# A change to a kernel

A Trainium2 kernel in Tile for eight cores. Each change is traced through the code before it is run; then its result is given, and at the end why.

## The inputs

From the reference program:

~~~python
kernel_name = 'mk_rec_standalone_d1_rec_r8_55eb64'
_drawn_inputs = setup_float32
def setup_float32(seed: int=0):
    np.random.seed(seed)
    _w = jnp.asarray
    def _rec_inputs():
        import jax
        import jax.numpy as jnp
        _rk = jax.random.key(0)
        r_x = -0.000849101 + 1.0004 * jax.random.normal(jax.random.fold_in(_rk, 1), (512, 39, 16), jnp.float32)
        return r_x
    r_x = _rec_inputs()
    def _L0_rec_setup():
        import jax, jax.numpy as jnp
        import numpy as np
        LAYER_SIZES = [128, 128, 128]
        F0 = 39
        D = 16
        B = 256
        key = jax.random.key(0)
        ks = jax.random.split(key, 4)
        field_nums = [F0, LAYER_SIZES[0] // 2, LAYER_SIZES[1] // 2]
        x = jax.random.normal(ks[0], (B, F0, D), dtype=jnp.float32)
        W0 = jax.random.normal(ks[1], (F0 * field_nums[0], LAYER_SIZES[0]), dtype=jnp.float32) * 0.05
        W1 = jax.random.normal(ks[2], (F0 * field_nums[1], LAYER_SIZES[1]), dtype=jnp.float32) * 0.05
        W2 = jax.random.normal(ks[3], (F0 * field_nums[2], LAYER_SIZES[2]), dtype=jnp.float32) * 0.05
        b0 = jnp.zeros((LAYER_SIZES[0],), jnp.float32)
        b1 = jnp.zeros((LAYER_SIZES[1],), jnp.float32)
        b2 = jnp.zeros((LAYER_SIZES[2],), jnp.float32)
        return {'x': x, 'W0': W0, 'W1': W1, 'W2': W2, 'b0': b0, 'b1': b1, 'b2': b2}
    _L0_rec_all = _L0_rec_setup()
    _L0_rec_in = {k: v for k, v in _L0_rec_all.items() if k in ('W0', 'W1', 'W2', 'b0', 'b1', 'b2')}
    del _L0_rec_all
    return {'r_x': r_x, 'L0_rec_W0': _L0_rec_in['W0'], 'L0_rec_W1': _L0_rec_in['W1'], 'L0_rec_W2': _L0_rec_in['W2'], 'L0_rec_b0': _L0_rec_in['b0'], 'L0_rec_b1': _L0_rec_in['b1'], 'L0_rec_b2': _L0_rec_in['b2']}
def setup_float32(seed=0):
    import zlib
    import numpy as np
    out = dict(_drawn_inputs(seed))
    spreads = {'L0_rec_b0': (0.0, 0.308), 'L0_rec_b1': (0.0, 0.481), 'L0_rec_b2': (0.0, 0.486)}
    factors = {}
    for name, (base, spread) in spreads.items():
        noise = np.random.default_rng([zlib.crc32(name.encode()), seed]).standard_normal(out[name].shape)
        drawn = base * np.exp(spread * noise) if base else spread * noise
        out[name] = jnp.asarray(drawn.astype(out[name].dtype))
    for name, factor in factors.items():
        out[name] = (out[name] * factor).astype(out[name].dtype)
    return out
def setup_inputs():
    return {k: jnp.asarray(v).astype(jnp.bfloat16) for k, v in setup_float32(0).items()}
~~~

## The kernel

This version passes the check below.

~~~python
from contextlib import ExitStack
import concourse.bass as bass
from concourse import mybir
BF = mybir.dt.bfloat16
F32 = mybir.dt.float32
ALU = mybir.AluOpType
ACTF = mybir.ActivationFunctionType
ENG = mybir.EngineType
def input_shard_spec():
    return {"r_x": (("core_a", "core_b", "hbm"), None, None)}
def dram(src, offset, dims):
    return bass.AP(tensor=src.tensor, offset=src.offset + offset, ap=[list(d) for d in dims])
def kernel(tc, ins, outs):
    nc = tc.nc
    x, W0, W1, W2 = (ins[k][:] for k in ("r_x", "L0_rec_W0", "L0_rec_W1", "L0_rec_W2"))
    biases = [ins[f"L0_rec_b{i}"][:] for i in range(3)]
    out = outs[0][:]
    engines = {ENG.PE, ENG.Activation, ENG.DVE, ENG.Pool, ENG.SP}
    with (
        tc.sbuf_pool(name="const", bufs=1) as cp,
        tc.tile_pool(name="dram", bufs=1, space=bass.MemoryType.DRAM) as dp,
        tc.sbuf_pool(name="zp", bufs=10) as zp,
        tc.sbuf_pool(name="xbp", bufs=6) as xbp,
        tc.sbuf_pool(name="rp", bufs=4) as rp,
        tc.psum_pool(name="acc", bufs=2) as accp,
        tc.psum_pool(name="sel", bufs=5) as selp,
        tc.psum_pool(name="ds", bufs=1) as dsp,
        tc.manual_schedule(engines=engines),
        ExitStack() as stack,
    ):
        R0 = 128
        P0 = 119
        LO = [0, 40, 72, 96, 112, 120]
        XO = 89
        xT = cp.tile([128, 1024], BF, name="xT")
        xv = x.rearrange("b f d -> f b d")
        WA = cp.tile([128, 8, 128], BF, name="WA")
        WB = cp.tile([128, 8, 128], BF, name="WB")
        def load_x(c):
            nc.sync.dma_start(
                out=xT[XO:128, 512 * c : 512 * c + 512].rearrange("f (b d) -> f b d", d=16),
                in_=xv[:, 32 - 32 * c : 64 - 32 * c, :],
            )
        def load_a(F):
            n, J = (40 - 8 * F, 8) if F < 4 else (7, 7)
            nc.sync.dma_start(
                out=WA[LO[F] : LO[F] + n, 0:J, :],
                in_=dram(W0, 320 * F * R0, [[R0, n], [39 * R0, J], [1, R0]]),
            )
        def load_b(F):
            n = 31 - 8 * F
            nc.gpsimd.dma_start(
                out=WB[LO[F] + 8 : LO[F] + 8 + n, :, :].rearrange("p j s -> p (j s)"),
                in_=dram(W0, (320 * F + 312) * R0, [[39 * R0, n], [1, 8 * R0]]),
            )
        JD = 6
        xD = dp.tile([40, 512], BF, name="xD")
        XD = cp.tile([128, JD, 512], BF, name="XD")
        def load_xd(eng, F):
            n = 40 - 8 * F if F < 4 else 7
            eng.dma_start(
                out=XD[LO[F] : LO[F] + n, :, :].rearrange("p j n -> p (j n)"),
                in_=dram(xD[:], 8 * F * 512, [[0, n], [1, JD * 512]]),
            )
        load_x(0)
        nc.sync.dma_start(
            out=xD[:].rearrange("f (b d) -> f b d", d=16), in_=dram(x, 0, [[16, 40], [624, 32], [1, 16]])
        )
        load_a(0)
        load_a(1)
        nc.scalar.preload_act_table(ACTF.Relu)
        warm = cp.tile([128, 512], BF, name="warm")
        nc.vector.memset(WB[:], 0.0)
        nc.vector.memset(warm[:], 0.0)
        nc.vector.memset(xT[0:XO, :], 0.0)
        Ie = cp.tile([128, 40], BF, name="Ie")
        nc.gpsimd.memset(Ie[:], 0.0)
        nc.gpsimd.affine_select(
            out=Ie[:], in_=Ie[:], compare_op=ALU.not_equal, fill=1.0, base=-XO,
            pattern=[[-1, 40]], channel_multiplier=1,
        )
        nc.gpsimd.memset(WA[96:P0, 7, :], 0.0)
        bt = cp.tile([128, 3], BF, name="bt")
        def load_bias(eng, i):
            eng.dma_start(out=bt[:, i : i + 1], in_=biases[i].unsqueeze(1))
        for F in (2, 3, 4):
            load_a(F)
        for F in range(4):
            load_b(F)
        Dall = cp.tile([128, 6, 128], BF, name="Dall")
        EX = cp.tile([128, 120], BF, name="EX")
        E2 = cp.tile([128, 8, 120], BF, name="E2")
        for F in range(5):
            nc.vector.tensor_copy(EX[:, LO[F] : LO[F + 1]], Ie[:, 8 * F : 40])
        for F in range(5):
            copy = nc.scalar.copy if F < 2 else nc.vector.tensor_copy
            n = 40 - 8 * F
            copy(E2[:, :, LO[F] : LO[F] + n], Ie[:, 8 * F : 8 * F + 8].unsqueeze(2).broadcast_to([128, 8, n]))
        for i in range(2):
            nc.scalar.copy(Dall[:, 3 * i : 3 * i + 3, :].rearrange("p a b -> p (a b)"), warm[:, 0:384])
        load_xd(nc.gpsimd, 0)
        load_xd(nc.gpsimd, 1)
        load_bias(nc.gpsimd, 0)
        load_xd(nc.sync, 2)
        load_x(1)
        load_xd(nc.sync, 3)
        load_xd(nc.sync, 4)
        I = cp.tile([128, 128], BF, name="I")
        SH = cp.tile([128, 2, 128], BF, name="SH")
        def constants():
            nc.gpsimd.memset(I[:], 0.0)
            nc.gpsimd.affine_select(
                out=I[:], in_=I[:], compare_op=ALU.not_equal, fill=1.0, base=0,
                pattern=[[-1, 128]], channel_multiplier=1,
            )
            for q in range(2):
                nc.gpsimd.tensor_copy(
                    SH[:, q, :].rearrange("p (f g) -> p f g", f=4),
                    I[:].rearrange("p (g q) -> p q g", q=2)[:, q : q + 1, 0:32].broadcast_to([128, 4, 32]),
                )
        xb = cp.tile([128, 10, 1024], BF, name="xb")
        W1s = cp.tile([128, 10, 2, 128], BF, name="W1s")
        W2s = cp.tile([128, 10, 2, 128], BF, name="W2s")
        Ws = [None, W1s, W2s]
        def load_xb(t, c0=0, c1=2):
            n = 4 if t < 9 else 3
            N = 512 * (c1 - c0)
            nc.sync.dma_start(
                out=xb[0 : 32 * n, t, 512 * c0 : 512 * c1],
                in_=xT[XO + 4 * t : XO + 4 * t + n, 512 * c0 : 512 * c1].unsqueeze(1).broadcast_to([n, 32, N]),
            )
        def load_w(l, src, t0, t1):
            if t1 < 10:
                nc.sync.dma_start(
                    out=Ws[l][:, t0:t1, :, :].rearrange("p t q s -> p t (q s)"),
                    in_=src[256 * t0 : 256 * t1, :].rearrange("(t p q) s -> p t (q s)", p=128, q=2),
                )
            else:
                nc.sync.dma_start(
                    out=Ws[l][0:96, 9, :, :].rearrange("p q s -> p (q s)"),
                    in_=src[2304:2496, :].rearrange("(p q) s -> p (q s)", q=2),
                )
        def load_w2():
            for q in range(2):
                for fs in range(4):
                    T = 10 if fs < 3 else 9
                    nc.sync.dma_start(
                        out=W2s[32 * fs : 32 * fs + 32, 0:T, q, :],
                        in_=dram(W2, (64 * fs + 32 * q) * R0, [[R0, 32], [256 * R0, T], [1, R0]]),
                    )
        load_xb(0, 0, 1)
        load_xb(1, 0, 1)
        load_w(1, W1, 0, 3)
        load_xb(2, 0, 1)
        load_xb(9)
        load_w(1, W1, 9, 10)
        load_xb(3, 0, 1)
        load_xb(4, 0, 1)
        load_w(1, W1, 3, 9)
        for t in range(5, 9):
            load_xb(t)
        for t in range(5):
            load_xb(t, 1, 2)
        every = cp.tile([32, 8, 512], BF, name="every")
        slots = [every[:, :, 0:384], every[:, :, 384:512]]
        mine = [cp.tile([32, n], BF, name=f"mine{n}") for n in (384, 128)]
        dum = dsp.tile([128, 512], F32, name="dum", bufs=1)
        def dummy(n, cols=512):
            for _ in range(n):
                nc.tensor.matmul(dum[:, 0:cols], lhsT=warm[:, 0:128], rhs=warm[:, 0:cols], start=True, stop=True)
        XA = cp.tile([128, 2, 512], BF, name="XA")
        Wf = cp.tile([128, 8, 128], BF, name="Wf")
        acc, R, H = {}, {}, {}
        def sel(c, w):
            p = selp.tile([128, 512], F32, name="selps")
            nc.tensor.matmul(p[0:P0, :], lhsT=w, rhs=xT[:, 512 * c : 512 * c + 512], start=True, stop=True)
            return p
        def xa(c):
            copy = nc.vector.tensor_copy if c == 0 else nc.scalar.copy
            copy(XA[0:P0, c, :], sel(c, EX[:, 0:P0])[0:P0, :])
        POOL = ((0, 0), (0, 4))
        DIRECT = ((0, 2), (0, 5))
        ORDER = [[2, 1, 0, 5, 3, 6, 4, 7], [0, 1, 2, 3, 4, 5, 6, 7]]
        Z0 = {}
        SRC = {}
        def sel0(c, j):
            SRC[c, j] = sel(c, E2[:, j, 0:P0])
        def src0(c, j):
            if c == 1 and j < JD:
                SRC[c, j] = XD[:, j, :]
                return
            if (c, j) not in SRC:
                sel0(c, j)
            p = SRC[c, j]
            if (c, j) not in DIRECT:
                SRC[c, j] = xbp.tile([128, 512], BF, name="xs")
                nc.scalar.copy(SRC[c, j][0:P0, :], p[0:P0, :])
        def mul0(c, j):
            z = zp.tile([128, 512], BF, name="z0", bufs=16)
            eng = nc.gpsimd if (c, j) in POOL else nc.vector
            eng.tensor_tensor(out=z[0:P0, :], in0=SRC[c, j][0:P0, :], in1=XA[0:P0, c, :], op=ALU.mult)
            Z0[c, j] = z
        def z0(c, j):
            src0(c, j)
            mul0(c, j)
        def mm0(c, k):
            if k == 0:
                acc[0, c] = accp.tile([128, 512], F32, name="acc")
            j = ORDER[c][k]
            nc.tensor.matmul(acc[0, c][:], lhsT=Wf[0:P0, j, :], rhs=Z0[c, j][0:P0, :], start=k == 0, stop=k == 7)
        def fold(j0, j1):
            nc.vector.tensor_tensor(out=Wf[0:P0, j0:j1, :], in0=WA[0:P0, j0:j1, :], in1=WB[0:P0, j0:j1, :], op=ALU.add)
        def relu(l, c):
            r = rp.tile([128, 512], BF, name="R")
            nc.scalar.activation(r[:], acc[l, c][:], ACTF.Relu, bias=bt[:, l : l + 1])
            R[l, c] = r
        def repl(l, c):
            h = rp.tile([128, 2, 512], BF, name="H")
            for q in range(2):
                if l == 0 and (c == 0 or q == 0):
                    p = selp.tile([128, 512], F32, name="selps")
                    nc.tensor.matmul(p[:], lhsT=SH[:, q, :], rhs=R[l, c][:], start=True, stop=True)
                    nc.scalar.copy(h[:, q, :], p[:])
                    continue
                for fs in range(4):
                    dst = h[32 * fs : 32 * fs + 32, q, :]
                    if l == 1 and (q == 0 or (c == 0 and fs < 2)):
                        ch = slice(32 * q, 32 * q + 32)
                        nc.scalar.activation(dst, acc[l, c][ch, :], ACTF.Relu, bias=bt[ch, l : l + 1])
                    else:
                        nc.sync.dma_start(out=dst, in_=R[l, c][32:64, :] if l == 1 else R[l, c][q : 64 : 2, :])
            H[l, c] = h
        D = {(l, c): Dall[:, 2 * l + c, 0:32] for l in range(3) for c in range(2)}
        def dsum_pool(l, c):
            src = R[l, c][:].rearrange("p (b d) -> p b d", d=16)
            for w in (8, 4, 2, 1):
                if w > 1:
                    t = rp.tile([128, 32, w], F32, name=f"ds{w}", bufs=2)
                    dst = t[:]
                else:
                    dst = D[l, c].unsqueeze(2)
                nc.gpsimd.tensor_tensor(out=dst, in0=src[:, :, 0:w], in1=src[:, :, w : 2 * w], op=ALU.add)
                src = dst
        def zpool(l, c):
            z = zp.tile([96, 2, 512], BF, name="zq", bufs=3)
            for q in range(2):
                nc.gpsimd.tensor_tensor(
                    out=z[:, q, :], in0=xb[0:96, 9, 512 * c : 512 * c + 512], in1=H[l - 1, c][0:96, q, :], op=ALU.mult,
                )
            return z
        def zgroup(l, c, t0, T, q0, Q):
            z = zp.tile([128, 4, 512], BF, name="z")
            zv = z[:, 0 : T * Q, :].rearrange("p (t q) n -> p t q n", q=Q)
            nc.vector.tensor_tensor(
                out=zv,
                in0=xb[:, t0 : t0 + T, 512 * c : 512 * c + 512].unsqueeze(2).broadcast_to([128, T, Q, 512]),
                in1=H[l - 1, c][:, q0 : q0 + Q, :].unsqueeze(1).broadcast_to([128, T, Q, 512]),
                op=ALU.mult,
            )
            return zv
        def dview(a):
            return a.rearrange("p (b d) -> p b d", d=16)
        SPLIT = (0, 9, 14, 16)
        def mmgroup(l, c, zv, t0, T, q0, Q, start, stop, lo=0, hi=16):
            at = (l, c) if lo == 0 else (l, c, lo)
            n = zv.shape[0]
            for u in range(T):
                for q in range(Q):
                    nc.tensor.matmul(
                        acc[at][:, 0 : 32 * (hi - lo)], lhsT=Ws[l][0:n, t0 + u, q0 + q, :],
                        rhs=dview(zv[:, u, q, :])[:, :, lo:hi],
                        start=start and u == 0 and q == 0, stop=stop and u == T - 1 and q == Q - 1,
                    )
        ORDERS = {
            (1, 0): [(0, 2, 0, 1), (0, 2, 1, 1), (2, 1, 0, 1)] + [(t, 1, 0, 2) for t in range(3, 9)],
            (1, 1): [(5, 1, 0, 1), (6, 3, 0, 1), (0, 3, 0, 1), (3, 2, 0, 1), (0, 3, 1, 1), (3, 3, 1, 1), (6, 2, 1, 1)],
            (2, 0): [(0, 4, 0, 1), (4, 4, 0, 1), (0, 4, 1, 1), (4, 4, 1, 1), (8, 1, 0, 2)],
            (2, 1): [(0, 4, 0, 1), (4, 4, 0, 1), (0, 4, 1, 1), (4, 2, 1, 1), (6, 2, 1, 1), (8, 1, 0, 2)],
        }
        POOLED = {(1, 0): (1, 1), (1, 1): (3, 4), (2, 0): (3, 3), (2, 1): (0, 1)}
        EXTRA = {(1, 0): ((2, 1),), (1, 1): ((8, 1),)}
        def zextra(l, c, t, q):
            z = zp.tile([128, 1, 1, 512], BF, name="ze", bufs=2)
            nc.gpsimd.tensor_tensor(
                out=z[:, 0, 0, :], in0=xb[:, t, 512 * c : 512 * c + 512], in1=H[l - 1, c][:, q, :], op=ALU.mult
            )
            return z[:]
        def layer(l, c, hooks, mid=None):
            acc[l, c] = accp.tile([128, 512], F32, name="acc")
            final = (l, c) == (2, 1)
            hi = SPLIT[1] if final else 16
            for lo in SPLIT[1:3] if final else ():
                acc[l, c, lo] = selp.tile([128, 512], F32, name="selps")
            zq = zpool(l, c)[:].unsqueeze(1)
            ze = [(t, q, zextra(l, c, t, q)) for t, q in EXTRA.get((l, c), ())]
            groups = ORDERS[l, c]
            n = len(groups)
            zs = {}
            for gi, g in enumerate(groups):
                if gi not in zs:
                    zs[gi] = zgroup(l, c, *g)
                if gi == 0 and mid:
                    zs[1] = zgroup(l, c, *groups[1])
                    mid()
                mmgroup(l, c, zs[gi], *g, gi == 0, gi == n - 1, 0, hi)
                if final:
                    for at in ((), (0,), (1,), (2,), (3,), ())[gi]:
                        mmgroup(l, c, zs[at], *groups[at], at == 0, False, *SPLIT[1:3])
                if gi in hooks:
                    hooks[gi]()
                for q in range(2):
                    if gi == POOLED[l, c][q]:
                        mmgroup(l, c, zq[:, :, q : q + 1, :], 9, 1, q, 1, False, False, 0, hi)
                if gi == n - 2:
                    for t, q, z in ze:
                        mmgroup(l, c, z, t, 1, q, 1, False, False)
            for lo, hi in zip(SPLIT[1:], SPLIT[2:]) if final else ():
                for gi, g in enumerate(groups):
                    if lo > SPLIT[1] or gi > 3:
                        mmgroup(l, c, zs[gi], *g, gi == 0, False, lo, hi)
                mmgroup(l, c, zq, 9, 1, 0, 2, False, True, lo, hi)
        dummy(3)
        xa(0)
        src0(0, 1)
        src0(0, 2)
        mul0(0, 2)
        mul0(0, 1)
        src0(0, 0)
        mul0(0, 0)
        src0(0, 4)
        mul0(0, 4)
        fold(0, 4)
        src0(0, 3)
        src0(0, 5)
        fold(4, 8)
        mul0(0, 5)
        mul0(0, 3)
        constants()
        z0(0, 6)
        z0(0, 7)
        mm0(0, 0)
        mm0(0, 1)
        xa(1)
        for k in range(2, 8):
            mm0(0, k)
        relu(0, 0)
        sel0(1, 6)
        sel0(1, 7)
        load_bias(nc.gpsimd, 1)
        cc = stack.enter_context(
            tc.collective(replica_groups=[list(range(8))], shared_outs=slots, sems=2)
        )
        for j in range(6):
            z0(1, j)
        for k in range(2):
            mm0(1, k)
        repl(0, 0)
        for k in range(2, 6):
            mm0(1, k)
        src0(1, 6)
        src0(1, 7)
        def mid0():
            mul0(1, 6)
            mul0(1, 7)
        def rest1():
            mm0(1, 6)
            mm0(1, 7)
            hook(0, 1)()
            dsum_pool(0, 0)
        def rest3():
            repl(0, 1)
            load_bias(nc.sync, 2)
            load_w2()
        def hook(l, c):
            def f():
                relu(l, c)
                if l == 1:
                    repl(l, c)
                dsum_pool(l, c)
            return f
        def tr(c, l):
            cols = (64 * l, 64 * l + 64) if l < 2 else (128, 256)
            rhs = I[:, 64:128] if l < 2 else I[:]
            nc.tensor.matmul(tps[:, c, cols[0] : cols[1]], lhsT=Dall[:, 2 * l + c, :], rhs=rhs, start=True, stop=True)
        layer(1, 0, {1: rest1, 3: rest3}, mid0)
        layer(1, 1, {0: hook(1, 0)})
        tps = dum[:].rearrange("p (c s) -> p c s", c=2)
        layer(2, 0, {0: hook(1, 1)})
        rows = out.rearrange("(r p) f -> p r f", p=64)
        def send(i):
            inc = cc.remote_dma_broadcast_einops(
                slots[i], mine[i][:], remote_sem=cc.sems[i], repeat="R p f -> S p R f"
            )
            cc.wait_inc(cc.sems[i], inc, acquire=[slots[i]])
        def early():
            for c, l in ((0, 0), (0, 1), (1, 0), (1, 1)):
                tr(c, l)
            nc.scalar.copy(mine[0][:, 256:384], tps[0:32, 1, 0:128])
        def finish0():
            tr(0, 2)
            nc.scalar.copy(mine[0][:, 0:256], tps[0:32, 0, :])
            send(0)
            nc.sync.dma_start(out=rows[32:64, :, :], in_=every[:, :, 0:256])
        layer(2, 1, {0: hook(2, 0), 1: early, 3: finish0})
        res = tps[0:32, 1, 128:256]
        D2 = cp.tile([128, 32], BF, name="D2")
        for i, at in enumerate(((2, 1), (2, 1, SPLIT[1]), (2, 1, SPLIT[2]))):
            w = SPLIT[i + 1] - SPLIT[i]
            r = rp.tile([128, 32, w], BF, name=f"r{i}", bufs=1)
            nc.scalar.activation(
                r[:].rearrange("p b d -> p (b d)"), acc[at][:, 0 : 32 * w], ACTF.Relu, bias=bt[:, 2:3]
            )
            if i < 2:
                parts = [(D[2, 1], D2[:])[i]]
                with nc.allow_low_precision("partial sums over d are rounded once, to bf16"):
                    nc.vector.tensor_reduce(out=parts[0], in_=r[:], op=ALU.add, axis=mybir.AxisListType.X)
            else:
                parts = [r[:, :, d] for d in range(w)]
            for k, part in enumerate(parts):
                nc.tensor.matmul(res, lhsT=part, rhs=I[:], start=i == 0, stop=i == 2 and k == w - 1)
        nc.vector.tensor_copy(mine[1][:], res)
        send(1)
        nc.sync.dma_start(out=rows[0:32, :, :], in_=every[:, :, 256:512])
~~~

## The check

Each version is built for the chip and then run in the instruction-level simulator with its race detector on. The run must end, and the outputs must be finite and agree with the reference within bounds. A version can fail by a data race, a semaphore race, a deadlock, NaN or inf, wrong values, a read of memory that it has not written, or a refusal by the build. The simulator fills memory that was never written with NaN and refuses most reads of bytes that still belong to an earlier tile. Tile gives a tile its slot at its first write; tiles of one tag take their slots in the order in which the code first writes them, while other ready work may be reordered; a deadlock over slots is found when the kernel is built.

## Change 1, to the kernel above

~~~diff
--- before.py
+++ after.py
@@ -82,7 +82,11 @@
         nc.gpsimd.memset(WA[96:P0, 7, :], 0.0)
         bt = cp.tile([128, 3], BF, name="bt")
         def load_bias(eng, i):
-            eng.dma_start(out=bt[:, i : i + 1], in_=biases[i].unsqueeze(1))
+            src, dst = biases[i].unsqueeze(1), bt[:, i : i + 1]
+            if i == 0:
+                src = src.rearrange("(g q) o -> q g o", q=2)
+                dst = dst.rearrange("(q g) o -> q g o", q=2)
+            eng.dma_start(out=dst, in_=src)
         for F in (2, 3, 4):
             load_a(F)
         for F in range(4):
@@ -116,7 +120,7 @@
             for q in range(2):
                 nc.gpsimd.tensor_copy(
                     SH[:, q, :].rearrange("p (f g) -> p f g", f=4),
-                    I[:].rearrange("p (g q) -> p q g", q=2)[:, q : q + 1, 0:32].broadcast_to([128, 4, 32]),
+                    I[:, 64 * q : 64 * q + 32].unsqueeze(1).broadcast_to([128, 4, 32]),
                 )
         xb = cp.tile([128, 10, 1024], BF, name="xb")
         W1s = cp.tile([128, 10, 2, 128], BF, name="W1s")
@@ -207,7 +211,8 @@
             if k == 0:
                 acc[0, c] = accp.tile([128, 512], F32, name="acc")
             j = ORDER[c][k]
-            nc.tensor.matmul(acc[0, c][:], lhsT=Wf[0:P0, j, :], rhs=Z0[c, j][0:P0, :], start=k == 0, stop=k == 7)
+            w = Wf[0:P0, j, :].rearrange("p (g q) -> p q g", q=2)
+            nc.tensor.matmul(acc[0, c][:], lhsT=w, rhs=Z0[c, j][0:P0, :], start=k == 0, stop=k == 7)
         def fold(j0, j1):
             nc.vector.tensor_tensor(out=Wf[0:P0, j0:j1, :], in0=WA[0:P0, j0:j1, :], in1=WB[0:P0, j0:j1, :], op=ALU.add)
         def relu(l, c):
@@ -217,18 +222,18 @@
         def repl(l, c):
             h = rp.tile([128, 2, 512], BF, name="H")
             for q in range(2):
-                if l == 0 and (c == 0 or q == 0):
+                if (l, c) == (0, 0):
                     p = selp.tile([128, 512], F32, name="selps")
                     nc.tensor.matmul(p[:], lhsT=SH[:, q, :], rhs=R[l, c][:], start=True, stop=True)
                     nc.scalar.copy(h[:, q, :], p[:])
                     continue
                 for fs in range(4):
                     dst = h[32 * fs : 32 * fs + 32, q, :]
-                    if l == 1 and (q == 0 or (c == 0 and fs < 2)):
+                    if q == 0 or ((l, c) == (1, 0) and fs < 2):
                         ch = slice(32 * q, 32 * q + 32)
                         nc.scalar.activation(dst, acc[l, c][ch, :], ACTF.Relu, bias=bt[ch, l : l + 1])
                     else:
-                        nc.sync.dma_start(out=dst, in_=R[l, c][32:64, :] if l == 1 else R[l, c][q : 64 : 2, :])
+                        nc.sync.dma_start(out=dst, in_=R[l, c][32:64, :] if l == 1 else R[l, c][64:96, :])
             H[l, c] = h
         D = {(l, c): Dall[:, 2 * l + c, 0:32] for l in range(3) for c in range(2)}
         def dsum_pool(l, c):
@@ -380,7 +385,9 @@
             return f
         def tr(c, l):
             cols = (64 * l, 64 * l + 64) if l < 2 else (128, 256)
-            rhs = I[:, 64:128] if l < 2 else I[:]
+            rhs = I[:, 64:128] if l == 1 else I[:]
+            if l == 0:
+                rhs = I[:].rearrange("p (q g) -> p g q", q=2)[:, 32:64, :]
             nc.tensor.matmul(tps[:, c, cols[0] : cols[1]], lhsT=Dall[:, 2 * l + c, :], rhs=rhs, start=True, stop=True)
         layer(1, 0, {1: rest1, 3: rest3}, mid0)
         layer(1, 1, {0: hook(1, 0)})
~~~

### Trace

1. The hunks, in order.
   - `load_bias`: for `i == 0`, both sides of the DMA into `bt[:, 0:1]` become `q g o` views.
   - `constants`: `SH[:, q, :]` now copies `I[:, 64 * q : 64 * q + 32]`, broadcast four times.
   - `mm0`: `lhsT` becomes a `[119, 2, 64]` view of `Wf`, element step 2. It writes the `acc` banks of layer 0.
   - `repl`, conditions: `(0, 1)` with q=0 moves from a matmul through `selps` to four activations out of `acc[0, 1]`.
   - `repl`, DMA: the layer-0 source becomes `R[l, c][64:96, :]`.
   - `tr`: `rhs` for l=0 becomes a `[128, 32, 2]` view of `I`.

2. Channel order out of `mm0`. `rearrange("p (g q) -> p q g", q=2)` lists columns 0, 2, ..., 126 and then 1, 3, ..., 127.
   - Stationary column m = 64q + g is therefore weight column 2g + q.
   - Row 0 of `acc[0, c]` holds channel 0, row 1 channel 2, row 63 channel 126, row 64 channel 1 and row 127 channel 127.
   - Columns number 2 × 64 = 128, matching the 128 output rows. K = 119 on both operands.
   - The pattern keeps partitions in dim 0 and steps two elements along the row, the form that the Trainium skill (SBUF) gives for a compute operand.
   - All eight k use the same view, so the accumulation adds matching channels. `fold` still writes `Wf` in the natural order before it.

3. Does the bias follow that order? `relu(0, c)` reads `bt[:, 0:1]` by partition, so partition 64q + g needs bias 2g + q.
   - The source `(g q) o -> q g o` gives DRAM offset 2g + q at (q, g). The destination `(q g) o -> q g o` gives partition 64q + g.
   - First pair: (0,0) takes b0[0] to partition 0. Middle: (1,0) takes b0[1] to partition 64. Last: (1,63) takes b0[127] to 127.
   - In named indices the two sides agree.

4. Is the destination legal for a DMA? Its dims are [64 rows, 2], [1 row, 64], [1, 1], so the second dim moves by whole partitions.
   - The Trainium skill (DMA) warns that an SBUF-side pattern whose non-leading dim steps partitions builds, runs and mis-addresses, because the partition comes from dim 0 alone.
   - Read literally, only partitions 0 and 64 would be addressed properly. The other rows of column 0 would keep the NaN fill, and `relu(0, 0)` would read them.
   - Against that, 64 × one row is exactly the stride of the outer dim. The two dims are one linear run [1 row, 128], the same as the unsplit `bt[:, 0:1]`. The skill's example `(k p) f -> p k f` reorders partitions and cannot be joined so.
   - The two sides of a DMA need not have one shape: `load_xb` pairs a two-dim `xb[0 : 32 * n, t, ...]` with a three-dim `[n, 32, N]` source. An unsplit destination can thus be carried as 128 partitions beside a `[2, 64]` source.
   - Whether dims are joined before lowering is decided outside the printed lines. This place stays the main risk.

5. The `SH` selection. For q=0, `SH[k, 0, 32f + g]` is 1 where k = g. For q=1 it is 1 where k = 64 + g, with g in 0..31.
   - Row 64q + g of `R[0, 0]` is channel 2g + q, so h[32f + g, q] receives channel 2g + q. The old form took `I` column 2g + q from natural rows, the same channel.
   - The last g is 31: q=1 gives row 95, channel 63, the end of the hidden half.
   - The input is `[128, 1, 32]` broadcast to `[128, 4, 32]` against an output of that shape, on GpSimd in SBUF. `I` is written by the two GpSimd instructions above, a dependency Tile tracks.

6. `repl(0, 1)`. For q=0, `ch = slice(0, 32)` reads `acc[0, 1]` rows 0 to 31, channels 0, 2, ..., 62, with `bt[0:32, 0:1]` in the permuted order.
   - The four destinations are partitions 0, 32, 64 and 96 of `h[:, 0, :]`. Each activation rounds to bf16 once, as `relu` does.
   - For q=1, `q == 0` is false and `(l, c) == (1, 0)` is false, so four DMAs copy `R[0, 1][64:96, :]`, channels 1, 3, ..., 63.
   - For l=1 the condition reduces to the old one: c=0, q=1, fs<2 stays an activation; c=1, q=1 stays a DMA from `[32:64]`.

7. Is `acc[0, 1]` still alive when `rest3` reads it? Tag `acc` has two slots: `acc[0, 0]` and `acc[0, 1]` hold them, and `acc[1, 0]` takes the first after `relu(0, 0)`.
   - The second slot goes to `acc[1, 1]`, first written in `layer(1, 1)`, which the code calls after `layer(1, 0)` has run hook 3.
   - The new reads precede that write and become part of the release it waits for. They need `mm0(1, 7)`, issued in `rest1` at hook 1. No cycle arises.
   - PE meanwhile writes `acc[1, 0]` in another bank, so no same-bank collision appears.

8. `selps` and `H` slots. One `selps` tile disappears from `repl(0, 1)` with its matmul and copy. Later users only rotate through five slots differently, and none relied on that tile for ordering. `H` has four tiles in four slots, as before.

9. The direct output. `D[0, c]` row 64q + g sums channel 2g + q. `I[:].rearrange("p (q g) -> p g q", q=2)[:, 32:64, :]` lists columns 64q + g for g = 32..63 with q innermost.
   - Output column n = 2(g − 32) + q selects channel 2g + q = 64 + n. First: column 32, channel 64. Middle: g=48, q=0 gives n=32, channel 96. Last: column 127, channel 127.
   - That is 64 columns for `tps[:, c, 0:64]`. `mmgroup` already pairs a two-dim output with a three-dim moving operand.
   - l=1 keeps `I[:, 64:128]` and l=2 keeps `I[:]`; their weights are not permuted.

10. Weighing. Every consumer of the permuted layer-0 rows is adjusted: bias, both `repl` forms, `dsum_pool` (row-wise, indifferent) and `tr`. The riskiest new access is the split destination of the layer-0 bias. It rests on `dst.rearrange("(q g) o -> q g o", q=2)` being one uniform run of 128 partitions. The forecast is a pass, with that reservation.

Verdict before the run: it passes the check (chance of passing: 60 in 100).

### Result

The version was refused by the build.

~~~text
AssertionError: matmul: the stationary operand (lhsT) lowers to [[1024, 119], [1, 2], [2, 64]], which must be a [K, M] pattern with exactly one free dimension (got 3 dims including the partition dim); slice or rearrange lhsT so its free dims merge (the compiler back end: "RHS AP can only have one free dimension")
~~~

## Trying a fix

The message says that a stationary operand may have one free dimension beside the partitions. In `[[1024, 119], [1, 2], [2, 64]]`, 1024 is the row of `Wf` (8 × 128), 119 is `P0`, and the last two dims are q and g of the new line `w = Wf[0:P0, j, :].rearrange("p (g q) -> p q g", q=2)` in `mm0`. Merging them needs q to step 64 × 2 = 128 elements, but it steps 1. The change set this off where `lhsT` had been one contiguous run. A repair can supply the even channels and then the odd ones in a contiguous `Wf` row. `fold` writes every `Wf` column before any `mm0`, so it can permute without another instruction. The other `lhsT` operands have one free dimension. Separately, step 4's split SBUF destination can stay unsplit.

~~~diff
--- before.py
+++ after.py
@@ -86,5 +86,4 @@
             if i == 0:
                 src = src.rearrange("(g q) o -> q g o", q=2)
-                dst = dst.rearrange("(q g) o -> q g o", q=2)
             eng.dma_start(out=dst, in_=src)
         for F in (2, 3, 4):
@@ -212,8 +211,12 @@
                 acc[0, c] = accp.tile([128, 512], F32, name="acc")
             j = ORDER[c][k]
-            w = Wf[0:P0, j, :].rearrange("p (g q) -> p q g", q=2)
-            nc.tensor.matmul(acc[0, c][:], lhsT=w, rhs=Z0[c, j][0:P0, :], start=k == 0, stop=k == 7)
+            nc.tensor.matmul(acc[0, c][:], lhsT=Wf[0:P0, j, :], rhs=Z0[c, j][0:P0, :], start=k == 0, stop=k == 7)
         def fold(j0, j1):
-            nc.vector.tensor_tensor(out=Wf[0:P0, j0:j1, :], in0=WA[0:P0, j0:j1, :], in1=WB[0:P0, j0:j1, :], op=ALU.add)
+            nc.vector.tensor_tensor(
+                out=Wf[0:P0, j0:j1, :].rearrange("p j (q g) -> p j q g", q=2),
+                in0=WA[0:P0, j0:j1, :].rearrange("p j (g q) -> p j q g", q=2),
+                in1=WB[0:P0, j0:j1, :].rearrange("p j (g q) -> p j q g", q=2),
+                op=ALU.add,
+            )
         def relu(l, c):
             r = rp.tile([128, 512], BF, name="R")
~~~

Column 64q + g of `Wf` now holds channel 2g + q, so `mm0` takes one run of 128 columns and produces the same row order. The `fold` operands have three free dimensions, as in `zgroup`. The bias keeps its 128-partition destination against a `[2, 64, 1]` source, a pairing of ranks that `load_xb` already uses. What remains is that DMA's lowering and the three-dim `rhs` of `tr`, neither reached by the refused build. A pass is likely. Chance of passing: 82 in 100.

The patched version passed the check.

The run confirms the patch as a whole: the build accepts the one-run `lhsT`, and the outputs agree. The patched version was not run on a chip. The patch cures the fault for the check and keeps the permuted order; the bias destination is no longer a split view. No run tested the `fold` and bias hunks apart, so whether the split destination needed mending is not proven.

## Why change 1 failed

The rule comes from the message: a stationary operand is a [K, M] pattern with exactly one free dimension, so whatever free dims a view names must merge into one step and count. Before the change `lhsT=Wf[0:P0, j, :]` met it, one contiguous run of columns in natural order. The reordering can sit in `fold` instead, because a VectorE operand may carry several free dims, as those of `zgroup` do.

On a chip. The build refuses this version, so no program exists and nothing reaches a chip.

The trace in hindsight. Step 2 went wrong. It counted the columns correctly but closed legality with "the form that the Trainium skill (SBUF) gives for a compute operand". That passage is about where the partitions come from and how later dims step along the row; how many free dims a stationary operand may have is a separate question. Legality was assumed from a general rule. Every other `lhsT` in the kernel has one free dim, among them `SH[:, q, :]`, `E2[:, j, 0:P0]`, `Ws[l][0:n, t0 + u, q0 + q, :]` and even the strided `r[:, :, d]`. That was a hint; the exact limit is stated in the message.

Step 9's three-dim operand is the moving one, as in `mmgroup`. The patched version keeps it and passed. Step 10 put the main risk on the bias DMA of step 4. The message does not name that DMA, and the patched version has an unsplit destination, so no run shows whether the split one gives right values. The same pass bears out the channel order that steps 3, 5, 6 and 9 derived for the consumers of layer 0.

To carry over. When a change gives a matmul's `lhsT` a rearranged view, write out its step and count pairs and check that the free dims merge into one; a view that is fine as a moving operand need not be as the stationary one.
